# A change to a kernel

A Trainium2 kernel in raw Bass. Each change is traced through the code before it is run; then its result is given, and at the end why.

## The inputs

From the reference program:

~~~python
kernel_name = 'mk_decoder_preln_d1_seqx_r8_5c9738'
~~~

The reference program's inputs, by name, type and shape:

~~~text
x: float32 [4, 512, 128]
ctx_1024: float32 [4, 77, 128]
L0_attn_Wu: float32 [256, 128]
L0_attn_bu: float32 [256]
L0_attn_Wv: float32 [256, 128]
L0_attn_bv: float32 [256]
L0_attn_Wo: float32 [128, 256]
L0_attn_bo: float32 [128]
L0_attn_zero: float32 [8, 1]
L0_attn_pos: float32 [8, 255]
L0_xattn_Wq: float32 [128, 16, 64]
L0_xattn_Wk: float32 [128, 16, 64]
L0_xattn_Wv: float32 [128, 16, 64]
L0_xattn_Wo: float32 [16, 64, 128]
L0_xattn_proj: float32 [128, 64]
L0_ffn_router_w: float32 [8, 128]
L0_ffn_w_gate: float32 [8, 256, 128]
L0_ffn_w_up: float32 [8, 256, 128]
L0_ffn_w_down: float32 [8, 128, 256]
~~~

## The kernel

This version passes the check below. Parts that the changes do not touch are left out, as marked.

~~~python
import concourse.bass as bass
from concourse import mybir
from contextlib import ExitStack
F32 = mybir.dt.float32
F32R = mybir.dt.float32r
BF16 = mybir.dt.bfloat16
I32 = mybir.dt.int32
U32 = mybir.dt.uint32
ALU = mybir.AluOpType
ACT = mybir.ActivationFunctionType
AX = mybir.AxisListType
P = 128
NB = 4
POS = 512
TPB = POS // P
TILES = NB * TPB
D1 = 256
MH, MHD = 8, 32
CTX = 77
H, DH, M = 16, 64, 128
HA = P + 2
G = 4
NG = H // G
UNITS = H // 2
LAG = 3
E, HID = 8, 256
TOKENS = NB * POS
TOPK = 2
CAP = TOKENS
ROW = P + 2
PAD_ROW = E * CAP
BLOCKS = 40
RUN = TOPK * TOKENS // P + E - 1
RING = 8
XRING = 16
WRING = 8
AHEAD = 4
EARLY = 2 * RING
LATE = BLOCKS - EARLY
EBITS = 3
LN_EPS = 1e-5
RMS_EPS = 1e-8
RELU_EPS = 1e-3
RATIO = float(M) ** -0.5
NO_DEST = TOPK * TOKENS
def decoder_kernel(nc, x, ctxT, wuv, bu, bv, woaT, bo, coef, wk, wv, wq, wo, projT, router, wgu, wd,
                   out, xs, ys):
    with ExitStack() as ctx:
        def sb(name, shape, dt=F32, stack=ctx):
            return stack.enter_context(nc.sbuf_tensor(name, shape, dt))
        def sem(name):
            return ctx.enter_context(nc.semaphore(name))
        X = sb("X", [P, TILES, P])
# ... lines 54 to 63 left out
        ident = sb("ident", [P, P])
# ... lines 65 to 73 left out
        before = sb("before", [P, P], BF16)
# ... lines 75 to 80 left out
        base = sb("base", [P, E])
        table = sb("table", [1, BLOCKS], I32)
        word_of = sb("word_of", [1, BLOCKS // RING], I32)
        shifts = sb("shifts", [1, BLOCKS // RING, RING])
        with ExitStack() as first:
            def sa(name, shape, dt=F32):
                return sb(name, shape, dt, first)
            wuv_sb = sa("wuv_sb", [P, 2 * D1])
            projT_sb = sa("projT_sb", [P, 2 * M])
# ... lines 90 to 113 left out
        V_EPS, RSTD, STD, RMS, INV, SCALE, ONE_RSTD, NEG_SHIFT, SHIFT = range(9)
# ... lines 115 to 139 left out
        wgu_sb = sb("wgu_sb", [P, WRING, 2 * HID])
        xb = sb("xb", [P, XRING, ROW])
        xT = sb("xT", [P, 2, P])
        silu_g = sb("silu_g", [P, 2, HID])
        hid = sb("hid", [P, 2, HID])
        yo = sb("yo", [P, XRING, P])
        with ExitStack() as second:
            def sc(name, shape, dt=F32):
                return sb(name, shape, dt, second)
            relu_z = sc("relu_z", [P, 2, POS])
            q = sc("q", [P, 4, POS])
            rden = sc("rden", [P, 2, TPB])
        y_back = sb("y_back", [P, NB, TOPK, POS])
        bank = [ctx.enter_context(nc.psum_tensor(f"bank{i}", [P, POS], F32)) for i in range(2)]
        num = ctx.enter_context(nc.psum_tensor("num", [P, TPB, POS], F32))
        bank += [num[:, i, :] for i in range(4)]
        bank += [ctx.enter_context(nc.psum_tensor(f"bank{i}", [P, POS], F32)) for i in (6, 7)]
        bank = [b if i in (2, 3, 4, 5) else b[:, :] for i, b in enumerate(bank)]
        uv_bank, kv_bank, ks_bank, o_bank, t_bank = bank[0:2], bank[2:4], bank[4:6], bank[6], bank[7]
        fold_bank = uv_bank + ks_bank
        z_bank = bank[0:2]
# ... lines 161 to 186 left out
        z_full, relu_done, q_done = map(sem, ("z_full", "relu_done", "q_done"))
        num_done, rden_done, att_done = sem("num_done"), sem("rden_done"), sem("att_done")
        tb_full = sem("tb_full")
        ln3_stats, ln3_moments, ln3_step, y3_done, y3T_done, y3_twice = map(
# ... lines 191 to 193 left out
        dest_done, sent = sem("dest_done"), sem("sent")
        table_step = sem("table_step")
        ld_xb = [sem(f"ld_xb{j}") for j in range(XRING)]
        tx_full, xT_done = sem("tx_full"), sem("xT_done")
        gu_full, silu_done, hid_done = sem("gu_full"), sem("silu_done"), sem("hid_done")
        dn_full, yo_done = sem("dn_full"), sem("yo_done")
        y_sent = [sem(f"y_sent{j}") for j in range(XRING)]
        ld_y = [sem(f"ld_y{n}") for n in range(NB)]
        add_step = sem("add_step")
        stored = sem("stored")
        block = ctx.enter_context(nc.Block())
        def t_job(kind, n):
            order = [("xn", 0)]
            for m in range(1, NB):
                order += [("xn", m), ("y2", m - 1)]
            order += [("y2", NB - 1)]
            return order.index((kind, n))
        def split_matmul(ps, a_hi, a_lo, b_hi, b_lo, start=True, stop=True):
            nc.tensor.matmul(ps, a_hi, b_hi, start=start, stop=False)
            nc.tensor.matmul(ps, a_hi, b_lo, start=False, stop=False)
            return nc.tensor.matmul(ps, a_lo, b_hi, start=False, stop=stop)
        def batch(t, n):
            return t[:, n, :] if isinstance(n, int) else t[:, bass.ds(n, 1), :].rearrange("p a c -> p (a c)")
        def tile_of(n, t):
            return X[:, TPB * n + t, :] if isinstance(n, int) else \
                X[:, bass.ds(n * TPB + t, 1), :].rearrange("p a c -> p (a c)")
        xs_blocks = xs.rearrange("(a p) c -> p a c", p=P)
        x_view = x.rearrange("n (t p) d -> n p t d", p=P)
        out_view = out.rearrange("n (t p) d -> n p t d", p=P)
        ys_view = ys.rearrange("(n p a) d -> n p (a d)", n=NB, p=P)
        FILL_ROWS = xs_blocks.shape[1]
        CONSTS = 18 + RING
        WARM = 6
        FIRST = 3
        PE_MIXER, PE_Y2, ACT_Y2, DVE_Y2, POOL_LN2 = 2, 6, 6, 3, 2
        POOL_NORM = 3
        SCATTER = (10, 11, 12, 13)
        DVE_NORM = 0
        DVE_ROUTE = (3, 3, 3, 3, 3, 4, 4, 4)
        DVE_TABLE = 5
        ACT_Y3 = 5
        ACT_SECOND = 8
        PE_Y3, PE_LOGITS, PE_RANKS = 5, 6, 8
        ROUTE_STEPS = 21
        TAKEN_STEP, DIFF_STEP = 11, 13
        NEVER_ZERO = -1e-30
        FILLS = 3 * 16
        ROWS_EARLY, WORDS_EARLY, USED, ROWS_LATE, WORDS_LATE = 11, 14, 19, 32, 35
        LN1_STEPS = 10
        gu_bank, tx_bank, dn_bank = bank[0:2], bank[2:4], bank[4:6]
        def wait_past(eng, semaphore, value):
            if not isinstance(value, int) or value > 0:
                eng.wait_ge(semaphore, value)
        def over_batches(eng, body, end):
            body(0, None)
            for n in range(1, NB):
                body(n, n - 1)
            end()
        def wait_alone(eng, semaphore, value):
            eng.wait_ge(semaphore, value)
            if not isinstance(value, int):
                eng.sem_inc(waits_passed, 1)
        def pipeline(eng, stages, window=None, beside=None, late=None, moved=()):
            depth = max(lag for lag, _ in stages)
            def tick(i, j):
                for lag, fn in stages:
                    s = i * RING + (j - lag)
                    if 0 <= s < RUN and (fn, s) not in moved:
                        fn(s, (j - lag) % RING, i + (j - lag) // RING, *((j - lag,) if window else ()))
            for i in range(BLOCKS // RING):
                if late and i == EARLY // RING:
                    late()
                if window:
                    window(i)
                for j in range(RING):
                    tick(i, j)
                    for step in (beside or {}).get(i * RING + j, ()):
                        step()
            if window:
                window(BLOCKS // RING)
            for j in range(depth):
                tick(BLOCKS // RING, j)
        @block.sync
        def _(sp):
            for g in range(NG):
                part = slice(G // 2 * g, G // 2 * (g + 1))
                sp.dma_start(wk_sb[:, part, :], wk[:, part, :]).then_inc(ld_wk[g], 16)
# ... lines 281 to 306 left out
            def read_rows(first, last):
                for s in range(first, last):
                    rows_at[s] = sp.value_load(table[0:1, s:s + 1]).with_bounds(min_val=0, max_val=PAD_ROW)
            def load_rows(s):
                if s >= XRING:
                    sp.wait_ge(y_sent[s % XRING], s // XRING * 16)
                sp.dma_start(xb[:, s % XRING, :], xs[bass.ds(rows_at[s], P), :]).then_inc(ld_xb[s % XRING], 16)
            def load_weights(s):
                if s >= WRING:
                    sp.wait_ge(gu_full, s - WRING + 1)
                at = (rows_at[s] & ((E - 1) * CAP)).with_bounds(min_val=0, max_val=(E - 1) * CAP)
                sp.dma_start(wgu_sb[:, s % WRING, :], wgu_rows[bass.ds(at, CAP), :].rearrange("(p a) c -> p (a c)", p=P)
                             ).then_inc(ld_wgu[s % WRING], 16)
            sp.wait_ge(table_step, ROWS_EARLY)
            read_rows(0, AHEAD)
            for s in range(FIRST):
# ... lines 323 to 331 left out
            for s in range(WRING, EARLY):
# ... lines 333 to 335 left out
                load_weights(s)
            sp.wait_ge(table_step, ROWS_LATE)
            read_rows(EARLY, EARLY + XRING)
            for s in range(EARLY, EARLY + 2):
                load_weights(s)
# ... lines 341 to 343 left out
            for s in range(EARLY + 2, RUN):
                if s >= EARLY + XRING:
                    read_rows(s, s + 1)
                load_weights(s)
                load_rows(s)
            for j in (*range(RUN % XRING, XRING), *range(RUN % XRING)):
                sp.wait_ge(y_sent[j], len(range(j, RUN, XRING)) * 16)
            for n in range(NB):
                sp.dma_start(y_back[:, n, :, :].rearrange("p k c -> p (k c)"), ys_view[n, :, :]).then_inc(ld_y[n], 16)
# ... lines 353 to 357 left out
        def _(pool):
            g = nc.gpsimd
            made = []
            def const(ins):
                ins.then_inc(consts, 1)
                made.append(ins)
            const(g.memset(ident[:, :], 0.0))
            const(g.memset(p_mhalf[:, :], -0.5))
            const(g.memset(p_half[:, :], 0.5))
# ... lines 367 to 373 left out
            const(g.iota(iota_e[:, :], [[1, E]], base=0, channel_multiplier=0, allow_small_or_imprecise_dtypes=True))
            pool.wait_ge(consts, 11)
            const(g.affine_select(out=ident[:, :], in_=ident[:, :], compare_op=ALU.not_equal, fill=1.0,
                                  base=0, pattern=[[-1, P]], channel_multiplier=1))
            const(g.memset(vw[:, :, :, P:P + 1], 1.0))
# ... lines 379 to 381 left out
            const(g.affine_select(out=before[:, :], in_=before[:, :], compare_op=ALU.is_gt, fill=0.0,
                                  base=0, pattern=[[1, P]], channel_multiplier=-1))
            for j in range(RING):
                const(g.memset(shifts[:, :, j:j + 1], float(1 << EBITS * j)))
            const(g.iota(cap_e[:, :], [[CAP, E]], base=0, channel_multiplier=0, allow_small_or_imprecise_dtypes=True))
# ... lines 387 to 392 left out
            def ln1_chain(tiles, before):
# ... lines 394 to 407 left out
                for i, step in enumerate(steps):
                    pool.wait_ge(ln1_step, before + i)
                    step().then_inc(ln1_step, 1)
            def scales(n):
                pool.wait_ge(moments_done, TPB * (n + 1))
                ln1_chain(slice(TPB * n, TPB * (n + 1)), LN1_STEPS * n + 2)
            scales(0)
            def ln_rstd(var_ap, step_sem, count):
                g.tensor_scalar(var_eps[:, :], var_ap, LN_EPS, None, ALU.add).then_inc(step_sem, 1)
                pool.wait_ge(step_sem, count + 1)
                g.tensor_tensor(rstd[:, :], var_eps[:, :], p_mhalf[:, 0:TPB], ALU.pow).then_inc(step_sem, 1)
            def ln2(n):
                pool.wait_ge(ln2_moments, TPB * (n + 1))
                ln_rstd(moments_b[:, :, 1], ln2_step, 2 * n)
            def shortcut(n):
                pool.wait_ge(ln1_step, LN1_STEPS * (n + 1) + 2)
                pool.wait_ge(xn_done, TPB * (n + 1))
                for i in range(TPB * n, TPB * (n + 1)):
                    g.tensor_scalar(X[:, i, :], X[:, i, :], ln1[:, ONE_RSTD, i:i + 1], ln1[:, SHIFT, i:i + 1],
                                    ALU.mult, ALU.add).then_inc(shortcut_done, 1)
                if n == 0:
                    pool.wait_ge(ld_biaso, 16)
                pool.wait_ge(shortcut_done, TPB * (n + 1))
                g.tensor_tensor(X[:, TPB * n:TPB * (n + 1), :], X[:, TPB * n:TPB * (n + 1), :],
                                bias_o[:, :].unsqueeze(1).broadcast_to([P, TPB, P]), ALU.add).then_inc(biased, 1)
            for n in range(NB):
# ... lines 434 to 438 left out
                if n + 2 < NB:
                    scales(n + 2)
            pool.wait_ge(filled, FILLS)
            def third_norm(m):
                wait_alone(pool, ln3_moments, m * TPB + TPB)
                g.tensor_scalar(var_eps[:, :], moments_b[:, :, 1], LN_EPS, None, ALU.add).then_inc(ln3_step, 1)
                if not isinstance(m, int) or m > 0:
                    wait_alone(pool, sent, m * 16 * TOPK * TPB)
                pool.wait_ge(ln3_step, m * 2 + 1)
                g.tensor_tensor(rstd[:, :], var_eps[:, :], p_mhalf[:, 0:TPB], ALU.pow).then_inc(ln3_step, 1)
                g.tensor_copy(rows[:, :, :, P].bitcast(I32),
                              batch4(dest, m).rearrange("p a k t -> p (a k) t")).then_inc(dest_done, 1)
            def batch4(t, m):
                return t[:, m:m + 1, :, :] if isinstance(m, int) else t[:, bass.ds(m, 1), :, :]
            def scatter(m, t):
                if t == 0:
                    pool.wait_ge(dest_done, m + 1)
                    pool.sem_inc(waits_passed, 1)
                    wait_alone(pool, y3_twice, m + 1)
                    wait_alone(pool, route, m * ROUTE_STEPS + ROUTE_STEPS + 1)
                for k in range(TOPK):
                    g.indirect_dma_start(
                        out=xs, out_offset=bass.IndirectOffsetOnAxis(ap=slot_i[:, t, k:k + 1], axis=0),
                        in_=rows[:, k, t, :], in_offset=None).then_inc(sent, 16)
            def attention(n, m):
                for k in range(H):
                    if m is None and k == POOL_LN2:
                        ln2(NB - 1)
                    if m is not None and k == POOL_NORM:
                        third_norm(m)
                    for t in range(TPB):
                        if m is not None and k == SCATTER[t]:
                            scatter(m, t)
            def last_routing():
                third_norm(NB - 1)
            over_batches(pool, attention, last_routing)
            def send(s, j, turn):
                wait_alone(pool, yo_done, s + 1)
                g.indirect_dma_start(
                    out=ys, out_offset=bass.IndirectOffsetOnAxis(ap=xb[:, s % XRING, P:P + 1].bitcast(I32), axis=0),
                    in_=yo[:, s % XRING, :], in_offset=None, bounds_check=NO_DEST - 1, oob_is_err=False).then_inc(y_sent[s % XRING], 16)
            pipeline(pool, [(2, send)], beside={5: [lambda t=t: scatter(NB - 1, t) for t in range(TPB)]})
        @block.scalar
        def _(act):
            a = nc.scalar
            act.dma_start(projT_sb[0:DH, 0:M], projT).then_inc(ld_proj, 16)
            act.dma_start(projT_sb[DH:P, M:2 * M], projT).then_inc(ld_proj, 16)
            act.dma_start(X[:, 0:TPB, :], x_view[0, :, :, :]).then_inc(ld_x[0], 16)
            act.dma_start(ctxT_sb[:, :], ctxT).then_inc(ld_ctx, 16)
            a.preload_act_table(ACT.Silu)
            def copy(dst, src, **kw):
                return a.activation(dst, src, ACT.Copy, **kw)
            for g in range(NG):
                act.wait_ge(wk_full, g + 1)
                copy(key_hi[:, POS * g:POS * (g + 1)], fold_bank[g], scale=RATIO).then_inc(wk_hi_done, 1)
            act.wait_ge(ld_ctx, 16)
            copy(ctxT_hi[:, :], ctxT_sb[:, :]).then_inc(ctx_hi_done, 1)
            for g in range(NG):
                act.wait_ge(wvo_full, g + 1)
                copy(wvo_hi[:, POS * g:POS * (g + 1)], fold_bank[g]).then_inc(wvo_hi_done, 1)
            act.wait_ge(consts, CONSTS)
            def y2T_high(n):
                act.wait_ge(t_full, t_job("y2", n) + 1)
                copy(y2T_hi[:, n, :], t_bank).then_inc(y2T_hi_done, 1)
            def wq_high(g):
                act.wait_ge(wq_full, g + 1)
                copy(feat_hi[:, POS * g:POS * (g + 1)], uv_bank[0], scale=RATIO).then_inc(wq_hi_done, 1)
            for n in range(NB):
                def values(i):
                    f = NG * n + i
                    act.wait_ge(vw_full, f + 1)
                    if f >= 2:
                        act.wait_ge(ks_full, 2 * (f - 1))
                    copy(vw[:, i % 2, :, 0:P], kv_bank[1][0:CTX, :].rearrange("p (h d) -> p h d", h=G)).then_inc(vw_done, 1)
                def keep_kvw(u):
                    act.wait_ge(ks_full, UNITS * n + u + 1)
                    copy(kvw_sb[:, n, 2 * HA * u:2 * HA * (u + 1)], ks_bank[u % 2][:, 0:2 * HA]).then_inc(ks_free, 1)
                values(0)
                act.wait_ge(t_full, t_job("xn", n) + 1)
                if n:
                    act.wait_ge(uv_full, 4 * n)
                copy(xnT[:, :], t_bank).then_inc(t_free, 1)
                values(1)
                if n == 0:
                    act.wait_ge(ld_bias, 16 * 2)
                for i in range(4):
                    act.wait_ge(uv_full, 4 * n + i + 1)
                    if n and i == 2:
                        act.wait_ge(o_prod, n)
                    dst, bias = (v_hist[:, n, i, :], bias_v) if i < 2 else (u_sb[:, i - 2, :], bias_u)
                    a.activation(dst, uv_bank[i % 2], ACT.Silu, bias=bias[:, i % 2:i % 2 + 1]).then_inc(uv_evac, 1)
                keep_kvw(0)
# ... lines 531 to 538 left out
                keep_kvw(6)
                keep_kvw(7)
                if n:
                    y2T_high(n - 1)
            act.wait_ge(ks_free, UNITS * NB)
            act.wait_ge(wq_lo_done, NG)
            def turned_rows(m):
                act.wait_ge(tb_full, m + 1)
                copy(y3T[:, :], t_bank).then_inc(y3T_done, 1)
            def second_rows(m):
                act.wait_ge(y3_done, m * TPB + TPB)
                copy(rows[:, 1, :, 0:P], rows[:, 0, :, 0:P]).then_inc(y3_twice, 1)
            def second_silu(m):
                act.wait_ge(route, m * ROUTE_STEPS + DIFF_STEP + 1)
                a.activation(l_silu[:, :], l_diff[:, :], ACT.Silu).then_inc(silu_w_done, 1)
            def attention(n, m):
                for k in range(H):
                    f = n * H + k
                    act.wait_ge(z_full, f + 1)
                    wait_past(act, q_done, f - 1)
                    a.activation(relu_z[:, k % 2, :], z_bank[k % 2], ACT.Relu).then_inc(relu_done, 1)
                    wait_past(act, num_done, (f - 3) * TPB)
                    act.wait_ge(relu_done, f + 1)
                    if f == 0:
                        act.wait_ge(o_prod, NB)
                    copy(q[:, k % 4, :], relu_z[:, k % 2, :], bias=RELU_EPS).then_inc(q_done, 1)
                    if m is None and k == ACT_Y2:
                        y2T_high(NB - 1)
                    if m is not None and k == ACT_Y3:
                        turned_rows(m)
                        second_rows(m)
                    if m is not None and k == ACT_SECOND:
                        second_silu(m)
            over_batches(act, attention, lambda: None)
            def keep_x(s, j, turn):
                act.wait_ge(tx_full, s + 1)
                copy(xT[:, j % 2, :], tx_bank[j % 2][:, 0:P]).then_inc(xT_done, 1)
            def gate(s, j, turn):
                act.wait_ge(gu_full, s + 1)
                a.activation(silu_g[:, j % 2, :], gu_bank[j % 2][:, 0:HID], ACT.Silu).then_inc(silu_done, 1)
            def weigh(s, j, turn):
                act.wait_ge(dn_full, s + 1)
                a.activation(yo[:, s % XRING, :], dn_bank[j % 2][:, 0:P], ACT.Copy,
                             scale=xb[:, s % XRING, P + 1:P + 2]).then_inc(yo_done, 1)
            pipeline(act, [(0, keep_x), (1, gate), (2, weigh)], beside={
                2: [lambda: turned_rows(NB - 1)],
                3: [lambda: second_rows(NB - 1)],
                4: [lambda: second_silu(NB - 1)]})
        @block.vector
        def _(dve):
            v = nc.vector
            def lo(dst, src, hi, scale=1.0, op=ALU.mult):
                return v.scalar_tensor_tensor(dst, src, scale, hi, op, ALU.subtract)
            def first_moments(n):
                dve.wait_ge(ld_x[n], 16)
                for t in range(TPB * n, TPB * (n + 1)):
                    v.bn_stats(stats[:, t, :], X[:, t, :]).then_inc(stats_done, 1)
                dve.wait_ge(stats_done, TPB * (n + 1))
                for t in range(TPB * n, TPB * (n + 1)):
                    v.bn_aggr(moments[:, t, :], stats[:, t, :]).then_inc(moments_done, 1)
            def wk_low(g):
                dve.wait_ge(wk_hi_done, g + 1)
                part = slice(POS * g, POS * (g + 1))
                lo(key_lo[:, part], fold_bank[g], key_hi[:, part], RATIO).then_inc(wk_lo_done, 1)
            def wvo_low(g):
                dve.wait_ge(wvo_hi_done, g + 1)
                part = slice(POS * g, POS * (g + 1))
                lo(wvo_lo[:, part], fold_bank[g], wvo_hi[:, part]).then_inc(wvo_lo_done, 1)
            v.memset(warm[:, :], 1.0).then_inc(warm_set, 1)
            v.memset(projT_sb[0:DH, M:2 * M], 0.0).then_inc(apart, 1)
            v.memset(projT_sb[DH:P, 0:M], 0.0).then_inc(apart, 1)
            v.memset(wo_sb[0:DH, :, P:2 * P], 0.0).then_inc(apart, 1)
            v.memset(wo_sb[DH:P, :, 0:P], 0.0).then_inc(apart, 1)
# ... lines 612 to 618 left out
            def first_norm(n):
                dve.wait_ge(ln1_step, LN1_STEPS * (n + 1) + 2)
                if n:
                    dve.wait_ge(t_full, t_job("xn", n - 1) + 1)
                for t in range(TPB * n, TPB * (n + 1)):
                    v.tensor_scalar(xn[:, t % TPB, :], X[:, t, :], moments[:, t, 0:1], ln1[:, SCALE, t:t + 1],
                                    ALU.subtract, ALU.mult).then_inc(xn_done, 1)
            first_norm(0)
            steps = [0]
            def conv(ins):
                steps[0] += 1
                ins.then_inc(conv_step, 1)
            def residual(n):
                dve.wait_ge(o_full, n + 1)
                dve.wait_ge(biased, n + 1)
                part = X[:, TPB * n:TPB * (n + 1), :].rearrange("p t c -> p (t c)")
                v.tensor_tensor(part, part, o_bank, ALU.add).then_inc(o_free, 1)
                dve.wait_ge(o_free, n + 1)
                for t in range(TPB):
                    v.bn_stats(stats[:, t, :], X[:, TPB * n + t, :]).then_inc(ln2_stats, 1)
                dve.wait_ge(ln2_stats, TPB * (n + 1))
                for t in range(TPB):
                    v.bn_aggr(moments_b[:, t, :], stats[:, t, :]).then_inc(ln2_moments, 1)
            def second_norm(n):
                dve.wait_ge(ln2_step, 2 * (n + 1))
                for t in range(TPB):
                    v.tensor_scalar(y2[:, t, :], X[:, TPB * n + t, :], moments_b[:, t, 0:1], rstd[:, t:t + 1],
                                    ALU.subtract, ALU.mult).then_inc(y2_done, 1)
            def y2T_low(n):
                dve.wait_ge(y2T_hi_done, n + 1)
                lo(y2T_lo[:, n, :], t_bank, y2T_hi[:, n, :]).then_inc(t_free, 1)
            def wq_low(g):
                dve.wait_ge(wq_hi_done, g + 1)
                part = slice(POS * g, POS * (g + 1))
                lo(feat_lo[:, part], uv_bank[0], feat_hi[:, part], RATIO).then_inc(wq_lo_done, 1)
            def keys(n, i):
                f = NG * n + i
                dve.wait_ge(kp_full, f + 1)
                if f >= 2:
                    dve.wait_ge(ks_full, 2 * (f - 1))
                v.tensor_scalar(kp[:, i % 2, :], kv_bank[0][0:CTX, :], 0.0, RELU_EPS, ALU.max, ALU.add).then_inc(kp_done, 1)
# ... lines 660 to 662 left out
            for n in range(NB):
                def convolve(m):
                    for j in range(2):
                        if m == n:
                            conv(v.tensor_scalar(acc[:, n % 2, j, :], v_hist[:, 0, j, :], coef_sb[:, j, m:m + 1], None, ALU.mult))
                        else:
                            dve.wait_ge(conv_step, steps[0] - 1)
                            conv(v.scalar_tensor_tensor(acc[:, n % 2, j, :], v_hist[:, n - m, j, :], coef_sb[:, j, m:m + 1],
                                                        acc[:, n % 2, j, :], ALU.mult, ALU.add))
# ... lines 672 to 706 left out
            def over(ap, dim, shape):
                return ap.unsqueeze(dim).broadcast_to(shape)
            logits = o_bank[:, 0:TPB * E].rearrange("p (t e) -> p t e", e=E)
            rank = o_bank[:, 64:64 + TPB * E].rearrange("p (t e) -> p t e", e=E)
            total = o_bank[:, 128:128 + E]
            tcount = [0]
            def table_steps(first, count, start, stop):
                for make, wait in blocks_table(first, count)[start:stop]:
                    if wait and tcount[0]:
                        dve.wait_ge(table_step, tcount[0])
                    tcount[0] += 1
                    make().then_inc(table_step, 1)
            o = slice(0, 1)
            def blocks_table(first, count):
                steps = []
                def tstep(make, wait=True):
                    steps.append((make, wait))
# ... lines 724 to 726 left out
                index = seq[o, 0:count]
                tstep(lambda: v.scalar_tensor_tensor(t_cnt[o, :], base[o, :], 0.0 if early else float(P - 1), cap_e[o, :],
                                                     ALU.add, ALU.subtract))
                tstep(lambda: v.tensor_scalar(t_cnt[o, :], t_cnt[o, :], 7, None, ALU.arith_shift_right))
                tstep(lambda: v.tensor_copy(t_nb[o, :], t_cnt[o, :]))
                if not early:
                    tstep(lambda: v.tensor_tensor(t_nb[o, :], t_nb[o, :], t_used[o, 0:E], ALU.add))
                tstep(lambda: v.tensor_tensor(t_prod[o, :, :], tri[o, :, :], t_nb[o, :].unsqueeze(1).broadcast_to([1, E, E]), ALU.mult))
                tstep(lambda: v.tensor_scalar(t_jump[o, :], t_nb[o, :], -float(P), float(CAP), ALU.mult, ALU.add), False)
                if not early:
                    tstep(lambda: v.scalar_tensor_tensor(t_jump[o, :], t_skip[o, :], float(P), t_jump[o, :], ALU.mult, ALU.add))
                tstep(lambda: v.tensor_reduce(t_end[o, :], t_prod[o, :, :], AX.X, ALU.add))
# ... lines 739 to 743 left out
                if early:
                    tstep(lambda: v.tensor_scalar(table[o, 0:count], t_sum[o, 1, 0:count], float(PAD_ROW), None, ALU.min))
                else:
                    tstep(lambda: v.tensor_scalar(table[o, first:first + count], t_sum[o, 1, 0:count], t_first[o, 0:1],
                                                  float(PAD_ROW), ALU.add, ALU.min))
                assert len(steps) == (ROWS_EARLY if early else ROWS_LATE - USED)
                words = slice(first // RING, (first + count) // RING)
                tstep(lambda: v.scalar_tensor_tensor(t_sum[o, 0, 0:count], t_sum[o, 0, 0:count], float(E - 1),
                                                     shifts[o, 0:count // RING, :].rearrange("p a b -> p (a b)"),
# ... lines 753 to 765 left out
            def weighted_sum(n, h):
                f = n * H + h
                dve.wait_ge(num_done, f * TPB + TPB)
                banks = num[:, 2 * (h % 2):2 * (h % 2) + 2, 0:2 * HA].rearrange("p b (t c) -> p b t c", t=2)
                v.reciprocal(rden[:, h % 2, :].rearrange("p (b t) -> p b t", t=2), banks[:, :, :, P]).then_inc(rden_done, 1)
                wait_past(dve, att_done, f * TPB)
                dve.wait_ge(rden_done, f + 1)
                for t in range(TPB):
                    v.scalar_tensor_tensor(tile_of(n, t), banks[:, t // 2, t % 2, 0:P], rden[:, h % 2, t:t + 1], tile_of(n, t),
                                           ALU.mult, ALU.add).then_inc(att_done, 1)
            def third_moments(m):
                wait_alone(dve, att_done, m * H * TPB + H * TPB)
                for t in range(TPB):
                    v.bn_stats(stats[:, t, :], tile_of(m, t)).then_inc(ln3_stats, 1)
                wait_alone(dve, ln3_stats, m * TPB + TPB)
                for t in range(TPB):
                    v.bn_aggr(moments_b[:, t, :], stats[:, t, :]).then_inc(ln3_moments, 1)
            def third_norm(m):
                dve.wait_ge(ln3_step, m * 2 + 2)
                for t in range(TPB):
                    v.tensor_scalar(rows[:, 0, t, 0:P], tile_of(m, t), moments_b[:, t, 0:1], rstd[:, t:t + 1],
                                    ALU.subtract, ALU.mult).then_inc(y3_done, 1)
            def routing(m):
                count = [0]
                def step(make, wait=True):
                    if wait:
                        wait_alone(dve, route, m * ROUTE_STEPS + count[0] + 1)
                    count[0] += 1
                    make().then_inc(route, 1)
                kk, ke, e3 = [P, TPB, TOPK], [P, TPB, TOPK, E], [P, TPB, E]
                def top():
                    dve.wait_ge(logits_full, m + 1)
                    for t in range(TPB):
                        step(lambda: v.max(top_v[:, t, :], logits[:, t, :]), False)
                def top_index():
                    for t in range(TPB):
                        step(lambda: v.max_index(top_i[:, t, :], top_v[:, t, :], logits[:, t, :]), t == 0)
                def choose():
                    step(lambda: v.tensor_copy(top_f[:, :, :], top_i[:, :, 0:TOPK]))
                    step(lambda: v.tensor_tensor(chosen[:, :, :, :], over(top_f[:, :, :], 3, ke),
                                                 iota_e[:, :].unsqueeze(1).unsqueeze(1).broadcast_to(ke), ALU.is_equal))
                def take():
                    step(lambda: v.tensor_tensor(taken[:, :, :], chosen[:, :, 0, :], chosen[:, :, 1, :], ALU.add))
                def difference():
                    step(lambda: v.tensor_tensor(l_diff[:, :], top_v[:, :, 1], top_v[:, :, 0], ALU.subtract), False)
                    step(lambda: v.tensor_scalar(l_diff[:, :], l_diff[:, :], NEVER_ZERO, None, ALU.min))
                def slots():
                    dve.wait_ge(rank_full, m + 1)
                    step(lambda: v.tensor_tensor(slot_e[:, :, :], rank, over(base[:, :], 1, e3), ALU.add), False)
                    step(lambda: v.tensor_tensor(slot_k[:, :, :, :], chosen[:, :, :, :], over(slot_e[:, :, :], 2, ke), ALU.mult))
                def places():
                    step(lambda: v.tensor_reduce(slot_f[:, :, :], slot_k[:, :, :, :], AX.X, ALU.add))
                    step(lambda: v.tensor_tensor(base[:, :], base[:, :], total, ALU.add), False)
                    step(lambda: v.tensor_copy(slot_i[:, :, :], slot_f[:, :, :]))
                def weights():
                    weight = rows[:, :, :, P + 1]
                    step(lambda: v.reciprocal(l_inv[:, :], l_diff[:, :]), False)
                    dve.wait_ge(silu_w_done, m + 1)
                    step(lambda: v.tensor_tensor(weight[:, 1, :], l_silu[:, :], l_inv[:, :], ALU.mult))
                    step(lambda: v.tensor_scalar(weight[:, 0, :], weight[:, 1, :], -1.0, 1.0, ALU.mult, ALU.add))
                    assert count[0] == ROUTE_STEPS, count[0]
# ... lines 827 to 848 left out
            def last_routing():
                third_moments(NB - 1)
            over_batches(dve, attention, last_routing)
            def hidden(s, j, turn):
                dve.wait_ge(silu_done, s + 1)
                v.tensor_tensor(hid[:, j % 2, :], gu_bank[j % 2][:, HID:2 * HID], silu_g[:, j % 2, :], ALU.mult).then_inc(hid_done, 1)
# ... lines 855 to 864 left out
            for n in range(NB):
                dve.wait_ge(ld_y[n], 16)
                part = X[:, TPB * n:TPB * (n + 1), :].rearrange("p t c -> p (t c)")
                for k in range(TOPK):
                    v.tensor_tensor(part, part, y_back[:, n, k, :], ALU.add).then_inc(add_step, 1)
                    if k == 0:
                        dve.wait_ge(add_step, 2 * n + 1)
        @block.tensor
        def _(pe):
            def transposes(dst, srcs):
                for i, src in enumerate(srcs):
                    last = nc.tensor.transpose(dst[:, P * i:P * (i + 1)], src, ident[:, :])
                return last
            pe.wait_ge(warm_set, 1)
            for i in range(WARM):
                nc.tensor.matmul(t_bank, warm[:, 0:P], warm[:, :], start=True, stop=True)
            def project(ps, w, g):
                for i in range(G // 2):
                    last = nc.tensor.matmul(ps[:, 2 * M * i:2 * M * (i + 1)], w[:, G // 2 * g + i, :], projT_sb[:, :],
                                            start=True, stop=True)
                return last
            pe.wait_ge(ld_proj, 32)
            pe.wait_ge(apart, 2)
# ... lines 888 to 891 left out
            for g in range(NG):
                pe.wait_ge(ld_wvo[g // 2], 48)
                pe.wait_ge(wk_lo_done, g + 1)
                for i in range(G // 2):
                    last = nc.tensor.matmul(fold_bank[g][:, 2 * P * i:2 * P * (i + 1)], wv_sb[:, G // 2 * g + i, :],
                                            wo_sb[:, G // 2 * g + i, :], start=True, stop=True)
                last.then_inc(wvo_full, 1)
            def turn(kind, n):
                if t_job(kind, n):
                    pe.wait_ge(t_free, t_job(kind, n))
            def mixer_out(n):
                pe.wait_ge(o_prod, n + 1)
                if n == 0:
                    pe.wait_ge(ld_woa, 16)
                else:
                    pe.wait_ge(o_free, n)
                for t in range(TPB):
                    part = slice(P * t, P * (t + 1))
                    for j in range(2):
                        last = nc.tensor.matmul(o_bank[:, part], acc[:, n % 2, j, part], woa_sb[:, j, :],
                                                start=j == 0, stop=j == 1)
                last.then_inc(o_full, 1)
            def y2_back(n):
                pe.wait_ge(y2_done, TPB * (n + 1))
                turn("y2", n)
                transposes(t_bank, [y2[:, t, :] for t in range(TPB)]).then_inc(t_full, 1)
            for n in range(NB):
                c_hi, c_lo = (c[:, CTX * n:CTX * (n + 1)] for c in (ctxT_hi, ctxT_lo))
# ... lines 920 to 932 left out
                def kvw(u):
                    job = UNITS * n + u
                    if job >= 2:
                        pe.wait_ge(ks_free, job - 1)
                    pe.wait_ge(kp_done, NG * n + u // 2 + 1)
                    pe.wait_ge(vw_done, NG * n + u // 2 + 1)
                    for i in range(2):
                        h = 2 * (u % 2) + i
                        last = nc.tensor.matmul(ks_bank[u % 2][:, HA * i:HA * (i + 1)], kp[:, (u // 2) % 2, M * h:M * (h + 1)],
                                                vw[:, (u // 2) % 2, h, :], start=True, stop=True)
                    last.then_inc(ks_full, 1)
# ... lines 944 to 949 left out
                turn("xn", n)
                transposes(t_bank, [xn[:, t, :] for t in range(TPB)]).then_inc(t_full, 1)
                context(1)
                if n == 0:
                    pe.wait_ge(ld_wuv, 16)
                pe.wait_ge(t_free, t_job("xn", n) + 1)
                for i in range(4):
# ... lines 957 to 960 left out
                    w = slice(P * ((i + 2) % 4), P * ((i + 2) % 4 + 1))
                    nc.tensor.matmul(uv_bank[i % 2], wuv_sb[:, w], xnT[:, :], start=True, stop=True).then_inc(uv_full, 1)
                    if n and i == 0:
                        mixer_out(n - 1)
# ... lines 965 to 984 left out
            def features(n, h):
                wait_past(pe, relu_done, n * H + h - 1)
                part = slice(M * h, M * (h + 1))
                split_matmul(z_bank[h % 2], feat_hi[:, part], feat_lo[:, part], batch(y2T_hi, n), batch(y2T_lo, n)
                             ).then_inc(z_full, 1)
            def numerators(n, h):
                f = n * H + h
                pe.wait_ge(q_done, f + 1)
                kvw_h = batch(kvw_sb[:, :, HA * h:HA * (h + 1)], n)
                for t in range(TPB):
                    part = slice(P * t, P * (t + 1))
                    if t % 2 == 0:
                        wait_past(pe, att_done, (f - 2) * TPB + t + 2)
                    nc.tensor.matmul(num[:, 2 * (h % 2) + t // 2, HA * (t % 2):HA * (t % 2 + 1)], q[:, h % 4, part], kvw_h,
                                     start=True, stop=True).then_inc(num_done, 1)
            def turn_rows(m):
                pe.wait_ge(y3_done, m * TPB + TPB)
                transposes(t_bank, [rows[:, 0, t, 0:P] for t in range(TPB)]).then_inc(tb_full, 1)
            def router_logits(m):
                pe.wait_ge(y3T_done, m + 1)
                pe.wait_ge(route, m * ROUTE_STEPS + 1)
                for t in range(TPB):
                    last = nc.tensor.matmul(o_bank[:, E * t:E * (t + 1)], y3T[:, P * t:P * (t + 1)], router_sb[:, :],
                                            start=t == 0, stop=t == TPB - 1, skip_group_check=True)
                last.then_inc(logits_full, 1)
            def ranks(m):
                pe.wait_ge(route, m * ROUTE_STEPS + TAKEN_STEP + 1)
                nc.tensor.matmul(o_bank[:, 64:64 + TPB * E], before[:, :], taken[:, :, :].rearrange("p t e -> p (t e)"),
                                 start=True, stop=False, skip_group_check=True)
                for t in range(TPB):
                    if t + 1 < TPB:
                        nc.tensor.matmul(o_bank[:, 64 + E * (t + 1):64 + E * TPB].rearrange("p (a e) -> p a e", e=E), ones_bf[:, :],
                                         taken[:, t, :].unsqueeze(1).broadcast_to([P, TPB - 1 - t, E]),
                                         start=False, stop=False, skip_group_check=True)
                    last = nc.tensor.matmul(o_bank[:, 128:128 + E], ones_bf[:, :], taken[:, t, :],
                                            start=False, stop=t == TPB - 1, skip_group_check=True)
                last.then_inc(rank_full, 1)
            def attention(n, m):
                for k in range(H):
                    features(n, k)
                    if k >= LAG:
                        numerators(n, k - LAG)
                    elif m is not None:
                        numerators(m, k - LAG + H)
                    if m is None:
                        if k == PE_MIXER:
                            mixer_out(NB - 1)
                        if k == PE_Y2:
                            y2_back(NB - 1)
                        if k == H - 1:
                            pe.wait_ge(t_free, 2 * NB)
                    else:
                        if k == PE_Y3:
                            turn_rows(m)
                        if k == PE_LOGITS:
                            router_logits(m)
                        if k == PE_RANKS:
                            ranks(m)
            def last_routing():
                for h in range(H - LAG, H):
                    numerators(NB - 1, h)
            over_batches(pe, attention, last_routing)
            pe.wait_ge(table_step, WORDS_EARLY)
            pe.wait_ge(att_done, (NB * H - 1) * TPB)
            pe.wait_ge(ld_wd, 16)
            def turn_x(s, j, turn, offset):
                pe.wait_ge(ld_xb[s % XRING], s // XRING * 16 + 16)
                wait_past(pe, xT_done, s - 1)
                nc.tensor.transpose(tx_bank[j % 2][:, 0:P], xb[:, s % XRING, 0:P], ident[:, :]).then_inc(tx_full, 1)
            def gate_up(s, j, turn, offset):
                pe.wait_ge(ld_wgu[s % WRING], s // WRING * 16 + 16)
                pe.wait_ge(xT_done, s + 1)
                wait_past(pe, hid_done, s - 1)
                for c in range(2 * HID // P):
                    part = slice(P * c, P * (c + 1))
                    last = nc.tensor.matmul(gu_bank[j % 2][:, part], wgu_sb[:, s % WRING, part], xT[:, j % 2, :],
                                            start=True, stop=True)
                last.then_inc(gu_full, 1)
            def down(s, j, turn, offset):
                e = expert(offset)
                pe.wait_ge(hid_done, s + 1)
                wait_past(pe, yo_done, s - 1)
                for c in range(2):
                    part = slice(P * c, P * (c + 1))
                    last = nc.tensor.matmul(dn_bank[j % 2][:, 0:P], hid[:, j % 2, part], one_expert(wd_sb[:, bass.ds(e, 1), part]),
                                            start=c == 0, stop=c == 1)
                last.then_inc(dn_full, 1)
            words = []
            def load_experts(i):
                words[:] = [pe.value_load(word_of[0:1, bass.ds(w, 1)]) if not isinstance(w, int) or 0 <= w < BLOCKS // RING
                            else None for w in (i - 1, i)]
            def expert(offset):
                word = words[0] if offset < 0 else words[1]
                return ((word >> (EBITS * (offset % RING))) & (E - 1)).with_bounds(min_val=0, max_val=E - 1)
            def one_expert(ap):
                return ap.rearrange("p a c -> p (a c)")
            pipeline(pe, [(0, turn_x), (1, gate_up), (2, down)], load_experts, beside={
                2: [lambda: turn_rows(NB - 1)],
                3: [lambda: router_logits(NB - 1)],
                4: [lambda: ranks(NB - 1)]},
                late=lambda: pe.wait_ge(table_step, WORDS_LATE))
def kernel(**inputs):
    import numpy as np
    import concourse.bacc as bacc
    from concourse.bass_utils import run_bass_kernel_spmd
    w = {k.replace("L0_", ""): np.asarray(v) for k, v in inputs.items()}
    coef = np.concatenate([w["attn_zero"], w["attn_pos"][:, :NB - 1]], axis=1)
    arrays = {
        "x": w["x"],
        "ctxT": w["ctx_1024"].transpose(2, 0, 1).reshape(P, NB * CTX),
        "wuv": np.concatenate([w["attn_Wu"].T, w["attn_Wv"].T], axis=1),
        "bu": w["attn_bu"].reshape(2, P).T,
        "bv": w["attn_bv"].reshape(2, P).T,
        "woaT": w["attn_Wo"].T.reshape(2, P, P).transpose(1, 0, 2),
        "bo": np.tile(w["attn_bo"].reshape(1, P), (P, 1)),
        "coef": np.repeat(coef, MHD, axis=0).reshape(2, P, NB).transpose(1, 0, 2),
        "wk": w["xattn_Wk"].transpose(1, 2, 0).reshape(H // 2, P, P).transpose(1, 0, 2),
        "wv": w["xattn_Wv"].transpose(1, 2, 0).reshape(H // 2, P, P).transpose(1, 0, 2),
        "wq": w["xattn_Wq"].transpose(1, 2, 0).reshape(H // 2, P, P).transpose(1, 0, 2),
        "wo": w["xattn_Wo"].reshape(H // 2, P, P).transpose(1, 0, 2),
        "projT": w["xattn_proj"].T,
        "router": w["ffn_router_w"].T,
        "wgu": np.concatenate([w["ffn_w_gate"].transpose(0, 2, 1), w["ffn_w_up"].transpose(0, 2, 1)], axis=2),
        "wd": w["ffn_w_down"].transpose(2, 0, 1).reshape(2, P, E, P).transpose(1, 2, 0, 3).reshape(P, E, HID),
    }
    nc = bacc.Bacc("TRN2", target_bir_lowering=False, num_devices=1)
    feed, args = {}, []
    for name, a in arrays.items():
        feed["in_" + name] = np.ascontiguousarray(a)
        args.append(nc.dram_tensor("in_" + name, a.shape, F32, kind="ExternalInput").ap())
    out = nc.dram_tensor("out", (NB, POS, P), F32, kind="ExternalOutput").ap()
    dispatched = nc.dram_tensor("dispatched", (PAD_ROW + P, ROW), F32, kind="Internal").ap()
    expert_out = nc.dram_tensor("expert_out", (TOPK * TOKENS, P), F32, kind="Internal").ap()
    decoder_kernel(nc, *args, out, dispatched, expert_out)
    r = run_bass_kernel_spmd(nc, [feed], core_ids=[0])
    return r.results[0]["out"]
~~~

## The check

Each version is built for the chip and then run in the instruction-level simulator with its race detector on. The run must end, and the outputs must be finite and agree with the reference within bounds. A version can fail by a data race, a semaphore race, a deadlock, NaN or inf, wrong values, a read of memory that it has not written, or a refusal by the build. The simulator fills memory that was never written with NaN and refuses most reads of bytes that still belong to an earlier tile.

## Change 1, to the kernel above

~~~diff
--- before.py
+++ after.py
@@ -241,6 +241,8 @@
         ROWS_EARLY, WORDS_EARLY, USED, ROWS_LATE, WORDS_LATE = 11, 14, 19, 32, 35
         LN1_STEPS = 10
         gu_bank, tx_bank, dn_bank = bank[0:2], bank[2:4], bank[4:6]
+        def turned_x(s, j):
+            return t_bank[:, P * s:P * (s + 1)] if s < 2 else tx_bank[j % 2][:, 0:P]
         def wait_past(eng, semaphore, value):
             if not isinstance(value, int) or value > 0:
                 eng.wait_ge(semaphore, value)
@@ -477,7 +479,7 @@
                 g.indirect_dma_start(
                     out=ys, out_offset=bass.IndirectOffsetOnAxis(ap=xb[:, s % XRING, P:P + 1].bitcast(I32), axis=0),
                     in_=yo[:, s % XRING, :], in_offset=None, bounds_check=NO_DEST - 1, oob_is_err=False).then_inc(y_sent[s % XRING], 16)
-            pipeline(pool, [(2, send)], beside={5: [lambda t=t: scatter(NB - 1, t) for t in range(TPB)]})
+            pipeline(pool, [(2, send)], beside={4: [lambda t=t: scatter(NB - 1, t) for t in range(TPB)]})
         @block.scalar
         def _(act):
             a = nc.scalar
@@ -572,7 +574,7 @@
             over_batches(act, attention, lambda: None)
             def keep_x(s, j, turn):
                 act.wait_ge(tx_full, s + 1)
-                copy(xT[:, j % 2, :], tx_bank[j % 2][:, 0:P]).then_inc(xT_done, 1)
+                copy(xT[:, j % 2, :], turned_x(s, j)).then_inc(xT_done, 1)
             def gate(s, j, turn):
                 act.wait_ge(gu_full, s + 1)
                 a.activation(silu_g[:, j % 2, :], gu_bank[j % 2][:, 0:HID], ACT.Silu).then_inc(silu_done, 1)
@@ -1040,17 +1042,24 @@
                             router_logits(m)
                         if k == PE_RANKS:
                             ranks(m)
+            words = []
+            def load_experts(i):
+                words[:] = [pe.value_load(word_of[0:1, bass.ds(w, 1)]) if not isinstance(w, int) or 0 <= w < BLOCKS // RING
+                            else None for w in (i - 1, i)]
             def last_routing():
                 for h in range(H - LAG, H):
+                    if h == H - 1:
+                        pe.wait_ge(table_step, WORDS_EARLY)
+                        load_experts(0)
                     numerators(NB - 1, h)
             over_batches(pe, attention, last_routing)
-            pe.wait_ge(table_step, WORDS_EARLY)
-            pe.wait_ge(att_done, (NB * H - 1) * TPB)
             pe.wait_ge(ld_wd, 16)
             def turn_x(s, j, turn, offset):
                 pe.wait_ge(ld_xb[s % XRING], s // XRING * 16 + 16)
                 wait_past(pe, xT_done, s - 1)
-                nc.tensor.transpose(tx_bank[j % 2][:, 0:P], xb[:, s % XRING, 0:P], ident[:, :]).then_inc(tx_full, 1)
+                if s == 2:
+                    pe.wait_ge(att_done, (NB * H - 1) * TPB)
+                nc.tensor.transpose(turned_x(s, j), xb[:, s % XRING, 0:P], ident[:, :]).then_inc(tx_full, 1)
             def gate_up(s, j, turn, offset):
                 pe.wait_ge(ld_wgu[s % WRING], s // WRING * 16 + 16)
                 pe.wait_ge(xT_done, s + 1)
@@ -1069,16 +1078,15 @@
                     last = nc.tensor.matmul(dn_bank[j % 2][:, 0:P], hid[:, j % 2, part], one_expert(wd_sb[:, bass.ds(e, 1), part]),
                                             start=c == 0, stop=c == 1)
                 last.then_inc(dn_full, 1)
-            words = []
-            def load_experts(i):
-                words[:] = [pe.value_load(word_of[0:1, bass.ds(w, 1)]) if not isinstance(w, int) or 0 <= w < BLOCKS // RING
-                            else None for w in (i - 1, i)]
             def expert(offset):
                 word = words[0] if offset < 0 else words[1]
                 return ((word >> (EBITS * (offset % RING))) & (E - 1)).with_bounds(min_val=0, max_val=E - 1)
             def one_expert(ap):
                 return ap.rearrange("p a c -> p (a c)")
-            pipeline(pe, [(0, turn_x), (1, gate_up), (2, down)], load_experts, beside={
+            def next_experts(i):
+                if i:
+                    load_experts(i)
+            pipeline(pe, [(0, turn_x), (1, gate_up), (2, down)], next_experts, beside={
                 2: [lambda: turn_rows(NB - 1)],
                 3: [lambda: router_logits(NB - 1)],
                 4: [lambda: ranks(NB - 1)]},
~~~

### Trace

1. Hunks in order.
 - `turned_x(s, j)` is new: s = 0, 1 map to `t_bank` (bank 7) columns 0:128 and 128:256; other s map to `tx_bank[j % 2]`, banks 2 and 3, which are `num` slices 0 and 1.
 - Pool's last scatters move from `beside` 5 to 4.
 - ACT `keep_x` reads `turned_x(s, j)` into `xT`.
 - PE `load_experts` is defined earlier. `table_step >= WORDS_EARLY` (14) and `load_experts(0)` go before `numerators(NB - 1, 15)`.
 - The wait `att_done >= (NB * H - 1) * TPB` = 252 moves into `turn_x` at s == 2, and the transpose writes `turned_x(s, j)`.
 - The window callback becomes `next_experts`, which skips i = 0.

2. Operands. Each turned tile is [128, 128] fp32, 512 bytes per partition. The two tiles occupy bytes 0:1024 of the 2 KiB bank 7. TensorE may write PSUM and ScalarE may read it. Both sides call the same function with the same s and j, so the names agree: j = 0, 1 for s = 0, 1. Legal.

3. Is bank 7 free when `turn_x(0)` writes it? Its previous users are `turn_rows(2)` in `attention(3, 2)` at k = 5 and ACT's `turned_rows(2)`. PE then runs `router_logits(2)` at k = 6 with `pe.wait_ge(y3T_done, m + 1)` = 3, after ACT's copy. DVE's `y2T_low` reads of bank 7 are covered by `pe.wait_ge(t_free, 2 * NB)` in the first attention batch. Closed.

4. First trips of the PE pipeline, RING = 8.
 - Tick 0: `turn_x(0)` waits `ld_xb[0] >= 16`; `wait_past(pe, xT_done, -1)` emits nothing; it writes bank 7 columns 0:128 and increments `tx_full` to 1.
 - Tick 1: stage order is `turn_x(1)`, then `gate_up(0)`. `turn_x(1)` waits `ld_xb[1] >= 16`; `wait_past(pe, xT_done, 0)` emits nothing, because `value > 0` is false; it writes bank 7 columns 128:256.
 - Only afterwards does `gate_up(0)` wait `xT_done >= 1`.

 On ACT, `keep_x(0)` waits `tx_full >= 1` and then reads bank 7 columns 0:128.

5. Is the read by `keep_x(0)` ordered against the write by `turn_x(1)`? From `tx_full = 1` onwards ACT may read bank 7. PE has no wait on `xT_done` before its second transpose. The other wait, `ld_xb[1]`, belongs to an SP load whose issue is independent of ACT's copy. In the other direction `keep_x(0)` needs `tx_full` 1, not 2. So neither order is enforced. The bytes are disjoint, but both accesses cover all four quadrants of the same 2 KiB bank. The Trainium skill's PSUM page says a TensorE write and a ScalarE read on one bank and quadrant at once collide, disjoint columns included, and that the guard must be by bank and quadrant. Before the change s = 0 used bank 2 and s = 1 used bank 3, so skipping the wait for s = 1 was safe. Now it is an unordered bank conflict.

6. Can it overlap in time? Rows for s = 0 and 1 are requested by SP after `table_step` 11, while the new code puts `table_step` 14 before head 15's numerators. If both loads have landed by pipeline start, the two transposes run back to back, and ACT begins its read of tile 0 on the semaphore of the first. The overlap is the natural schedule. The surrounding code keeps a bank discipline: `numerators` waits at `t % 2 == 0` for `(f - 2) * TPB + t + 2`, both halves of a bank, before touching either.

7. Is bank 7 safe against `turn_rows(3)`, beside tick 2? In tick 2, `gate_up(1)` waits `xT_done >= 2`, so both ACT copies are complete before PE reaches `turn_rows`, which then writes all 512 columns. Closed.

8. Removal of the early `att_done >= 252`. Which banks relied on it?
 - `tx_bank` 2 and 3 (`num` 0, 1) were last used by head 14. 252 = 63 * 4 covers f = 62, head 14. First use is now s = 2, just behind the wait. Closed.
 - `gu_bank` 0 and 1 are `z_bank`. `gate_up(0)` follows `numerators(3, 15)`, which waited `q_done >= 64`, and ACT waits for each `relu_done` before each q copy. Closed.
 - `dn_bank` 4 and 5 (`num` 2, 3) hold head 15. `down(0)` waits `hid_done >= 1`. `hidden(0)` is issued on DVE after the attention body, whose queue the Trainium skill describes as strict FIFO. PE also passes the 252 wait at s = 2 before `down(0)`. Closed as far as printed.

9. Could `table_step >= 14` before `numerators(3, 15)` deadlock? DVE's `weighted_sum(3, 15)` needs `num_done` 256. If DVE placed the first 14 table steps after that, a cycle would form. The placing lies in left-out lines of DVE `attention`; only `DVE_TABLE = 5` is printed, which points to a start near head 5. No printed line shows a cycle.

10. `load_experts(0)`: w = -1 gives None and w = 0 gives a load of `word_of[0]`, after the step-14 wait. `next_experts(0)` leaves `words` intact. `down(0)` to `down(5)` have offsets 0 to 5 and use `words[1]`. At i = 1, w = 0 and 1 load; word 1 belongs to the early 16 blocks. At i = 2 `late` precedes the window. Trailing offsets are negative and use `words[0]`. Closed.

11. Pool scatter one tick earlier: `send(2)` is followed by `scatter(3, t)`, which still waits `dest_done`, `y3_twice` 4 and `route` 85. ACT's second rows come at beside 3, and the route needs `silu_w_done` from beside 4. None of these printed producers waits for `send(3)`. The data waits are intact. Closed.

12. Weighing. The table wait is a possible fault that depends on unseen lines. The bank 7 conflict follows from printed lines: PE's `turn_x(1)` write and ACT's `keep_x(0)` read share a bank with no ordering, and tiles loaded in time make them coincide. The remaining doubt is whether the detector judges disjoint columns of one bank. The forecast is a data race of the PSUM bank kind.

Verdict before the run: it fails with a data race (chance of passing: 30 in 100).

### Result

The version failed with a data race.

~~~text
PsumBankConflict: PSUM bank conflict (core 0): Activation READ(bank7) and the earlier PE WRITE(bank7) both use PSUM bank 7, partitions 0-31, and nothing orders them: the earlier instruction is PE instruction #768 and engine Activation is only synchronized with PE instructions through #767.
Prior Instruction I-4384 :  PE Matmult wait:S[ld_xb1]>=16 out=[dt.float32@bank7_set+128:[[512, 128], [1, 128]]] in=[dt.float32@ident_set:[[128, 128], [1, 128]], dt.float32@xb_set+130:[[2080, 128], [1, 128]]] start_tensor_calc=True stop_tensor_calc=True is_transpose=True tile_size=(128, 128) tile_position=(0, 0)  update:S[tx_full]++1
Current Instruction I-1771 : ACT Activation wait:S[tx_full]>=1 out=[dt.float32@xT_set:[[256, 128], [1, 128]]] in=[dt.float32@bank7_set:[[512, 128], [1, 128]], 0, 1, 0] func=ActivationFunctionType.Copy  update:S[xT_done]++1
~~~

## Trying a fix

Steps 4 and 5 found it: PE instruction #768, the transpose of `turn_x(1)`, writes bank 7 beside ACT's `keep_x(0)` read, which is synchronized only through #767. `wait_past(pe, xT_done, 0)` emits nothing; the shared bank needs `xT_done >= 1` there.

~~~diff
--- before.py
+++ after.py
@@ -1057,5 +1057,5 @@
             def turn_x(s, j, turn, offset):
                 pe.wait_ge(ld_xb[s % XRING], s // XRING * 16 + 16)
-                wait_past(pe, xT_done, s - 1)
+                wait_past(pe, xT_done, 1 if s == 1 else s - 1)
                 if s == 2:
                     pe.wait_ge(att_done, (NB * H - 1) * TPB)
~~~

The second transpose now waits until ACT has copied the first tile, so each bank 7 write follows the earlier read. ACT's first copy needs only `tx_full` 1, so no cycle arises. From s = 2 the two alternating banks keep the old count, and `gate_up(1)` still guards `turn_rows(3)`. The message shows the second transpose was reached, so the table wait did not block. The remaining risk is later: the scatter moved to 4, beside left-out DVE steps. Chance of passing: 88 in 100.

The patched version passed the check.

The run confirms the cause and the added wait; the version was not run on a chip. The patch cures the fault: with both tiles in bank 7 the second transpose and the first copy must be ordered one way or the other. The wait for `xT_done` 1 is one way, not the only one as the try has it: `keep_x(0)` could wait for `tx_full` 2 instead, which makes no cycle because `turn_x(1)` precedes `gate_up(0)`; this was not run. It gives up any overlap of the second transpose with the first copy. A separate bank for tile 1, such as `o_bank`, is another place to mend; it would also need DVE's earlier reads of `o_bank` in `routing(2)` to be over by then, and the lines that place those reads are left out. The earlier scatter passed only with the rest, and no run tested it alone.

## Why change 1 failed

The deciding rule is that two engines must be ordered per PSUM bank and quadrant, not per column. It comes from the result and the Trainium skill's PSUM page. Before the change, `tx_bank[j % 2]` gave the first two tiles banks 2 and 3, so the skipped wait at s = 1 was harmless. The same page settles the chip: such an overlap raises `PSUM_COLLISION`, status 1004, and the reader mostly gets wrong data.

The trace in hindsight. Steps 4 and 5 decided it and hold. Step 8 closed `dn_bank` on queue order and the 252 wait, which stops at head 14. The firmer line is `wait_alone(dve, att_done, m * H * TPB + H * TPB)`, 256 at m = 3, issued on DVE before `hidden(0)`. Step 6's load timing was a guess, and the unordered pair does not need it. Step 9 rested on left-out DVE lines; the patched version keeps the table wait and passes, so that wait does not deadlock. The failing result also settles step 12's doubt: disjoint columns of one bank do count as a conflict.

To carry over. When double-buffered PSUM tiles are moved into one bank, recheck every guard that allowed one tile in flight: the write of the next tile must be ordered with the other engine's read by bank and quadrant, first trips with skipped waits included.
